# A change to a kernel

A Trainium2 kernel in raw Bass. Each change is traced through the code before it is run; then its result is given, and at the end why.

## The kernel

This version passes the check below. Parts that the changes do not touch are left out, as marked.

~~~python
from collections import namedtuple
from contextlib import ExitStack
import concourse.bass as bass
from concourse import mybir
F32 = mybir.dt.float32
BF16 = mybir.dt.bfloat16
I32 = mybir.dt.int32
ALU = mybir.AluOpType
ACT = mybir.ActivationFunctionType
AX_X = mybir.AxisListType.X
P = 128
D = 128
B = 8
T = 512
NT = T // P
N_STATE = 16
FF = 352
FQ = 16
FB = FF // FQ
KF = 3
HEADS_A = 16
DH_A = 64
GA = HEADS_A // 2
TAPS = 4
WIN = 2
ROOT_SCALE = 1.8348544414191587e-20
ROPE_ORDER = ((0, 0), (0, 1), (1, 0), (1, 1), (0, 2), (2, 0))
HEADS_B = 16
# ... lines 29 to 34 stand in the diff
         "bqk", "cos", "sin", "ones_dh")
LN_EPS = 1e-5
RMS_EPS = 1e-6
EXP_MASK = 0x7F800000
STEP = 2.0 ** 22
ROUND = 1.5 * STEP
ABOVE = 1.0 + 2.0 ** -21
def wait_apart(engine, w, sem, value):
    engine.wait_ge(sem, value)
    engine.sem_inc(w.passed, 1)
def named(**items):
    return namedtuple("Named", items)(*items.values())
class Stage:
    opened = {}
    def __init__(self, nc, name):
        self.opened[name] = self.opened.get(name, 0) + 1
        self.used = []
        self.nc, self.name, self.stack = nc, f"{name}{self.opened[name]}", ExitStack()
    def __enter__(self):
        return self
    def __exit__(self, *a):
        if a[0] is None and self.used:
            self.nc.clear_and_free_semaphores(self.used)
            self.nc.all_engine_barrier()
        self.stack.close()
    def sb(self, name, shape, dt=F32):
        return self.stack.enter_context(self.nc.sbuf_tensor(f"{self.name}_{name}", shape, dt))
    def ps(self, name, shape, dt=F32):
        return self.stack.enter_context(self.nc.psum_tensor(f"{self.name}_ps_{name}", shape, dt))
    def sems(self, names):
        found = {n: self.nc.alloc_semaphore(f"{self.name}_{n}") for n in names.split()}
        self.used += found.values()
        return named(**found)
# ... lines 68 to 78 left out
def pipeline_pairs(engine, step, number=B):
# ... lines 80 to 95 left out
def layernorm_stage(nc, name, w, src, dst, loading=False):
    HALF = B // 2
    with Stage(nc, name) as st:
# ... lines 99 to 103 left out
        s = st.sems("cent kept sq var lnv rstd vr vrr fine wide norm")
        with st.block() as block:
# ... lines 106 to 110 left out
            def _(pe):
                def center(n):
                    pe.wait_ge(s.kept, max(n - HALF - 1, 0))
                    pe.matmul(bps[n % (HALF + 2)][:, :], w.center[:, :], src[:, n, :], start=True, stop=True).then_inc(s.cent, 1)
# ... lines 115 to 119 left out
                def widen(k):
# ... lines 121 to 123 left out
                    for j in range(HALF):
                        rows = slice(32 * j, 32 * j + 32)
                        pe.matmul(wide[HALF * k + j][:, :], w.rowsel[rows, :], fine[k][rows, :], start=True, stop=True).then_inc(s.wide, 1)
# ... lines 127 to 135 left out
            def _(act):
# ... lines 137 to 140 left out
                def root(k):
# ... lines 142 to 144 left out
                    act.activation(rstd[k][:, :], lnv[k][:, :], ACT.Exp, scale=-0.5).then_inc(s.rstd, 1)
# ... lines 146 to 153 left out
            def _(dve):
# ... lines 155 to 164 left out
                def scale(n):
                    dve.wait_ge(s.wide, n + 1)
                    dve.tensor_tensor(dst[:, n, :], dst[:, n, :], wide[n][:, :], ALU.mult).then_inc(s.norm, 1)
# ... lines 168 to 173 left out
def store_output(nc, X, out):
    with Stage(nc, "store") as st:
        s = st.sems("y")
        with st.block() as block:
            @block.sync
            def _(sp):
                for b in range(0, B, 2):
                    sp.dma_start(out[:, b:b + 2, :], X[:, b:b + 2, :]).then_inc(s.y, 16)
                sp.wait_ge(s.y, 16 * B // 2)
def prepare_weights(nc, w, X):
    with Stage(nc, "prep") as st:
# ... lines 185 to 187 left out
        scale = st.sb("scale", [P, nblk])
# ... lines 189 to 196 left out
        s = st.sems("zero load x step quant prod copied tr trc act")
        with st.block() as block:
            @block.sync
            def _(sp):
                for k, dram in enumerate((w.gate_dram, w.up_dram)):
                    first = k * KF * P // FQ
# ... lines 203 to 215 left out
                def step(ins):
                    nonlocal n
                    n += 1
                    ins.then_inc(s.step, 1)
                    dve.wait_ge(s.step, n)
# ... lines 221 to 251 left out
            def _(pe):
# ... lines 253 to 257 left out
                for k in range(2):
                    for c in range(KF):
                        rows = min(P, FF - c * P)
                        src = q[0:rows, (k * KF + c) * P // FQ:(k * KF + c + 1) * P // FQ, :].rearrange("p a q -> p (a q)")
                        t = pe.transpose(tr[k][:, c * P:c * P + rows], src, w.ident[0:rows, 0:rows])
                    t.then_inc(s.tr, 1)
                for c in range(KF):
                    cols = min(P, FF - c * P)
                    a = (2 * KF * P + c * P) // FQ
                    src = q[:, a:a + cols // FQ, :].rearrange("p a q -> p (a q)")
# ... lines 268 to 278 left out
def ssm_stages(nc, w, X, XN):
    with Stage(nc, "ssm") as outer:
# ... lines 281 to 285 left out
        with Stage(nc, "ssmf") as st:
# ... lines 287 to 289 left out
            r1, mid, r2 = st.sb("r1", [96, T]), st.sb("mid", [96, T], BF16), st.sb("r2", [96, T])
# ... lines 291 to 294 left out
                    def step(n, h, last):
                        if n is not None:
                            pe.wait_ge(s.xst, n)
                            pe.matmul(xps[:, :], w.win[:, 0:P], XN[:, n, :], start=True, stop=True).then_inc(s.x, 1)
                            pe.wait_ge(s.sz, n)
                            pe.matmul(zps[:, :], w.win[:, P:2 * P], XN[:, n, :], start=True, stop=True).then_inc(s.z, 1)
                        if last is not None:
                            x = xs[1 - h]
                            pe.wait_ge(s.xs, last + 1)
                            pe.wait_ge(s.raw, last)
                            pe.matmul(rps[:, :], w.wx[:, :], x[:, :], start=True, stop=True).then_inc(s.r, 1)
                            pe.wait_ge(s.br1, last)
                            pe.matmul(bps[0:96, :], w.wbc[:, :], x[:, :], start=True, stop=True).then_inc(s.bc, 1)
                            pe.wait_ge(s.raw, last + 1)
                            pe.wait_ge(s.rl, last)
                            pe.matmul(dps[:, :], w.wdt[:, :], raw[:, :], start=True, stop=True).then_inc(s.proj, 1)
# ... lines 311 to 357 left out
        with Stage(nc, "ssmd") as st:
            HALVES = B // 2
            lw, neg = ([st.sb(f"{n}{k}", [P, 2, T]) for k in range(2)] for n in ("lw", "neg"))
            tps, masks = ([st.ps(f"{n}{k}", [P, 2, T]) for k in range(2)] for n in ("t", "mask"))
            s = st.sems("lw t1 t2 t3 neg mask fix delta dx")
            def pair(t, k):
# ... lines 364 to 401 left out
        with Stage(nc, "scan") as st:
# ... lines 403 to 407 left out
            yps, ops = st.ps("y", [P, T]), st.ps("out", [P, T])
# ... lines 409 to 414 left out
            with st.block() as block:
# ... lines 416 to 420 left out
                def _(pe):
                    pe.wait_ge(s.sel, 16)
                    def summed(m, p):
                        if p == 0:
                            pe.wait_ge(s.made, 3)
                            pe.wait_ge(s.ysum, m)
                        pe.wait_ge(s.hC, PAIRS * m + p + 1)
                        for j in range(2):
                            i = pe.matmul(yps[:, :], w.ident[:, :], hC[p % (BEHIND + 2)][:, j, :], start=(p == 0 and j == 0), stop=False)
                        if p == PAIRS - 1:
                            i = pe.matmul(yps[:, :], skip[:, :], XS[:, m, :], start=False, stop=True)
                        i.then_inc(s.sum, 1)
                    def project(m):
                        pe.wait_ge(s.gated, m + 1)
                        pe.wait_ge(s.kept, 3 * m)
                        pe.matmul(ops[:, :], wcent[:, :], DX[:, m, :], start=True, stop=False)
                        pe.matmul(ops[:, :], w.center[:, :], XN[:, m, :], start=False, stop=True).then_inc(s.out, 1)
                    def step(n, last):
                        for p in range(PAIRS):
                            if n is not None:
                                pe.wait_ge(s.scan, count(n, PAIRS, p - 1))
                                for j in range(2):
                                    m = pe.matmul(bps[p % 2][:, j, :], selbc[:, 2 * p + j, :], BC[:, n, :], start=True, stop=True)
                                m.then_inc(s.b, 1)
                                pe.wait_ge(s.csb, PAIRS * n + p)
                                for j in range(2):
                                    m = pe.matmul(cps[:, j, :], selbc[:, N_STATE + 2 * p + j, :], BC[:, n, :], start=True, stop=True)
                                m.then_inc(s.c, 1)
                            if p < BEHIND:
                                if last is not None:
                                    summed(last, PAIRS - BEHIND + p)
                            elif n is not None:
                                summed(n, p - BEHIND)
                            if last is not None and p == PAIRS - 3:
                                project(last)
# ... lines 456 to 459 left out
                    def step(n, last):
                        for p in range(PAIRS):
                            if n is not None:
                                wait_apart(act, w, s.scan, count(n, PAIRS, p - 1))
                                for j in range(2):
                                    k = 2 * p + j
                                    m = act.activation(dA[p % 2][:, j, 1:T], DL[:, n, 1:T], ACT.Exp, scale=w.decay[:, k:k + 1])
                                m.then_inc(s.dA, 1)
                                act.wait_ge(s.c, PAIRS * n + p + 1)
                                act.wait_ge(s.hC, count(n, PAIRS, p - 1))
                                act.activation(csb[p % 2][:, :, :], cps[:, :, :], ACT.Copy).then_inc(s.csb, 1)
                            if last is not None and p == BEHIND:
                                act.wait_ge(s.sum, PAIRS * last + PAIRS)
                                act.activation(DX[:, last, :], yps[:, :], ACT.Copy).then_inc(s.ysum, 1)
                            if last is not None and p == PAIRS - 2:
                                act.wait_ge(s.out, last + 1)
                                act.activation(DL[:, last, :], ops[:, :], ACT.Copy).then_inc(s.kept, 1)
                                act.activation(XS[:, last, :], ops[:, :], ACT.Square).then_inc(s.kept, 1)
                                act.activation(X[:, last, :], X[:, last, :], ACT.Identity, bias=w.ln_b).then_inc(s.kept, 1)
# ... lines 479 to 496 left out
                    def step(n, last):
                        for p in range(PAIRS):
                            if n is not None:
                                dve.wait_ge(s.b, PAIRS * n + p + 1)
                                dve.wait_ge(s.scan, count(n, PAIRS, p - 1))
                                dx = DX[:, n, :].rearrange("p (o t) -> p o t", o=1).broadcast_to([P, 2, T])
                                dve.tensor_tensor(bps[p % 2][:, :, :], dx, bps[p % 2][:, :, :], ALU.mult).then_inc(s.dBx, 1)
                                recur(n, p)
# ... lines 505 to 520 left out
        with Stage(nc, "ln_ssm") as st:
# ... lines 522 to 527 left out
            with st.block() as block:
                @block.tensor
                def _(pe):
# ... lines 531 to 534 left out
                    def widen(k):
                        pe.wait_ge(s.fine, k + 1)
                        for j in range(HALF):
                            rows = slice(32 * j, 32 * j + 32)
# ... lines 539 to 551 left out
                def _(dve):
# ... lines 553 to 559 left out
                    def scale(n):
# ... lines 561 to 572 left out
def ffn0_stages(nc, w, X):
# ... lines 574 to 577 left out
    with Stage(nc, "ffn") as outer:
        XQ = outer.sb("xq", [P, B, T])
        with Stage(nc, "fx") as st:
            TOK = 2 * NT
            NB = TOK * XB
            RING = 3
# ... lines 584 to 707 left out
        with Stage(nc, "fh") as st:
# ... lines 709 to 711 left out
            tps = [st.ps(f"t{k}", [P, KF, P]) for k in range(2)]
# ... lines 713 to 721 left out
            rows = "p e a q -> p e (a q)"
# ... lines 723 to 725 left out
            with st.block() as block:
                @block.tensor
                def _(pe):
# ... lines 729 to 740 left out
                    def turn(j):
                        pe.wait_ge(s.hq, j + 1)
                        pe.wait_ge(s.ht, max(2 * j - 2, 0))
                        for c in range(KF):
                            cols = min(P, FF - c * P)
                            i = pe.transpose(tps[j % 2][0:cols, c, :], hq[j % NT][:, c * P // FQ:(c * P + cols) // FQ, :].rearrange(flat), w.ident[:, :])
                        i.then_inc(s.t, 1)
# ... lines 748 to 774 left out
                    def turned(j):
                        m, t = divmod(j, NT)
                        act.wait_ge(s.t, j + 1)
                        act.wait_ge(s.y, max(m - 1, 0))
                        act.activation(HT[m % 2][:, 0:2, t * P:(t + 1) * P], tps[j % 2][:, 0:2, :], ACT.Copy).then_inc(s.ht, 1)
                        act.activation(HT[m % 2][0:FF - 2 * P, 2, t * P:(t + 1) * P], tps[j % 2][0:FF - 2 * P, 2, :], ACT.Copy).then_inc(s.ht, 1)
# ... lines 781 to 829 left out
                    def residual(m):
                        dve.wait_ge(s.y, m + 1)
                        dve.tensor_tensor(X[:, m, :], X[:, m, :], yps[m % 2][:, :], ALU.add).then_inc(s.x, 1)
# ... lines 833 to 858 left out
        V = st.sb("v", [P, NT, P + 1])
        AT = [st.sb(f"at{k}", [P, T - k * P]) for k in range(NT)]
        rs = st.sb("rs", [P, NT])
        ri = st.sb("ri", [P, NT])
# ... lines 863 to 866 left out
        tps = st.ps("t", [P, T])
        s = st.sems("ones xc u v uc vc a ac mask y rs ri yt t x")
        with st.block() as block:
            def turn(pe, i, t):
                pe.wait_ge(s.yt, NT * i + t + 1)
                pe.wait_ge(s.x, i)
                pe.transpose(tps[:, t * P:(t + 1) * P], YT[t % 2][:, :], w.ident[:, :]).then_inc(s.t, 1)
# ... lines 874 to 935 left out
def norm_ffn1_stage(nc, w, X, out=None):
    HALF = B // 2
    with Stage(nc, "sf") as st:
# ... lines 939 to 946 left out
        with st.block() as block:
            @block.tensor
            def _(pe):
# ... lines 950 to 958 left out
                def widen(k):
                    pe.wait_ge(s.fine, k + 1)
                    pe.wait_ge(s.scaled, HALF * k)
                    for j in range(HALF):
                        rows = slice(32 * j, 32 * j + 32)
# ... lines 964 to 1008 left out
            def _(dve):
# ... lines 1010 to 1016 left out
                def scale(n):
# ... lines 1018 to 1053 left out
def forget_gates(nc, w, XN, ncum_rows, held):
    with Stage(nc, "fg") as st:
        fps = st.ps("f", [P, T])
        ab, e, ln, mn, ng, cum, r1, r2, ones = (st.sb(n, [P, T]) for n in ("ab", "e", "ln", "mn", "ng", "cum", "r1", "r2", "ones"))
# ... lines 1058 to 1114 left out
def forget_units(nc, w, X, XN, ncum_rows, held):
    U = B * GA
    AHEAD = 4 * WIN
# ... lines 1118 to 1138 left out
    with Stage(nc, "fu") as st:
# ... lines 1140 to 1151 left out
        DS = st.sb("ds", [P, 2, T - P])
# ... lines 1153 to 1165 left out
        kvps, sps, mps = (st.ps(n, [P, 2, T]) for n in ("kv", "s", "m"))
# ... lines 1167 to 1204 left out
        with st.block() as block:
# ... lines 1206 to 1253 left out
            def _(pe):
                def scores(b, blocks):
                    k, q, cr = KN[b % 3], QN[b % 3], CR[b % 3]
                    for t, at in blocks:
                        for h in range(2):
                            pe.matmul(sps[:, h, at:at + T - t * P], k[head(h), t * P:(t + 1) * P], q[head(h), t * P:T], start=(at == 0), stop=False)
                    pe.wait_ge(s.rr, b + 1)
                    for t, at in blocks:
                        for h in range(2):
                            pe.matmul(sps[:, h, at:at + T - t * P], cr[head(h), t * P:(t + 1) * P], RR[head(h), t * P:T], start=False, stop=False)
                    for t, at in blocks:
                        for j in range(2):
                            for h in range(2):
                                m = pe.matmul(sps[:, h, at + 64 * j:at + 64 * j + 64], w.mask2[head(h), j, :], w.eye2[head(h), 0, 0:64], start=False, stop=(j == 1 and t == blocks[-1][0]))
                    m.then_inc(s.sc, 1)
# ... lines 1269 to 1281 left out
                def values(p):
                    for t, e in ((0, P0[p % 2]), (1, P13[:, :, 0:3 * P]), (3, P13[:, :, 3 * P:T]), (2, P2)):
                        for h in range(2):
                            m = pe.matmul(nps[head(h), t * P:T], VT[p % VR][:, t, head(h)], e[:, h, :], start=(t == 0), stop=(t == 2))
                    m.then_inc(s.pv, 1)
                def denominators(p, k, alone):
                    first, rest = P0[p % 2], DS
# ... lines 1289 to 1380 left out
            def _(act):
                act.wait_ge(held.loaded, 16 * (GA + 2))
                for i in range(-AHEAD, U + OUT + 1):
# ... lines 1384 to 1439 left out
                    if real(b):
# ... lines 1441 to 1443 left out
                        act.activation(P0[b % 2][:, :, :], sps[:, :, :], ACT.Exp).then_inc(s.ex, 1)
# ... lines 1445 to 1450 left out
                    if real(p):
                        act.wait_ge(s.pv, p + 1)
# ... lines 1453 to 1456 left out
                    if real(b):
                        act.wait_ge(s.sc, 3 * b + 2)
                        act.wait_ge(s.pv, b)
                        act.wait_ge(s.ds, b)
                        act.activation(P13[:, :, :], sps[:, :, :], ACT.Exp).then_inc(s.ex, 1)
# ... lines 1462 to 1468 left out
            def _(dve):
                def gate(c):
                    dve.wait_ge(s.tg, c + 1)
                    dve.scalar_tensor_tensor(SG[:, :], SG[:, :], 1.0, sps[:, 1, :], ALU.add, ALU.mult).then_inc(s.sg, 1)
# ... lines 1473 to 1477 left out
                def add(o):
                    dve.wait_ge(s.wo, o // 2 + 1)
                    dve.tensor_tensor(X[:, o // GA, :], X[:, o // GA, :], mps[:, 0, :], ALU.add).then_inc(s.x, 1)
                def means(v):
                    dve.wait_ge(s.dsq, 4 * (v + 1))
                    dve.wait_ge(s.msq, min(v + 5, U // WIN))
                    dve.scalar_tensor_tensor(MS[64:96, :], ssps[64:96, :], 1e-30, MS[64:96, :], ALU.add, ALU.add).then_inc(s.mso, 1)
                def begin(i):
                    j, r = (i - 1) // WIN + 3, slice(0, rows_of(*windows(i - 1)).stop)
                    dve.wait_ge(s.fold, folded(j + 1))
                    dve.wait_ge(s.r, j)
                    dve.tensor_scalar(ROOT[r, :].bitcast(I32), VAR[r, :].bitcast(I32), 1, 0x7fffffff, ALU.logical_shift_right, ALU.bitwise_xor).then_inc(s.bits, 1)
                    if j >= ENDING:
                        newton(dve, j, r)
                dve.wait_ge(held.loaded, 16 * (GA + 2))
                for i in range(-AHEAD, U + 1):
# ... lines 1494 to 1500 left out
                    if real(b):
# ... lines 1502 to 1505 left out
                        dve.tensor_copy(MHL[:, :, :, 3], nm[:, :, :]).then_inc(s.hi, 1)
                        dve.wait_ge(s.hi, b + 1)
                        dve.tensor_tensor(MHL[:, :, :, 4], nm[:, :, :], MHL[:, :, :, 3], ALU.subtract).then_inc(s.ml, 1)
# ... lines 1509 to 1535 left out
                    if real(u):
                        dve.wait_ge(s.rb, 64 * (u + 1))
                        dve.wait_ge(s.set, 4)
                        dve.wait_ge(s.sc, seen(u - 2, 3))
# ... lines 1540 to 1566 left out
            def _(pool):
# ... lines 1568 to 1573 left out
                for i in range(-AHEAD, U + OUT + 1):
                    d, p, c, u = i + AHEAD - 1, i - 1, i - OUT, i + 2
# ... lines 1576 to 1590 left out
                    if real(u):
                        pool.wait_ge(s.rb, 64 * (u + 1))
                        pool.wait_ge(s.sc, seen(u - 2, 3))
# ... lines 1594 to 1596 left out
                        pool.wait_ge(s.sg, c + 1)
                        pool.wait_ge(s.nc, c + 1)
                        pool.tensor_tensor(NUM[c % NR][:, :], NUM[c % NR][:, :], SG[:, :], ALU.mult).then_inc(s.gated, 1)
                    q, o = windows(i - 2) if i % WIN == 0 else (None, None)
                    if q is not None or o is not None:
                        j, r = (i - 2) // WIN + 3, slice(0, rows_of(q, o).stop)
                        if j < ENDING:
                            newton(pool, j, r)
def rope_attention_stages(nc, w, X, XN):
    parts_dram = nc.dram_tensor("rope_parts", (3, 2, P, B, T), BF16, kind="Internal").ap()
    with Stage(nc, "ra") as outer:
        V = outer.sb("v", [P, B, T])
        stack = [outer.sb(f"stack{n}", [64 + ROPE_ROWS, HEADS_B // 2, T], BF16) for n in "qk"]
        parts = [outer.sb(n, [P, 2, B, T], BF16) for n in ("hi", "mid", "lo")]
# ... lines 1611 to 1617 stand in the diff
            src = parts_dram[part, j, :, n, :].rearrange("(p e d) t -> e d p t", e=2, d=DH_B)
            for e in range(2):
                rows = slice(64 * e + DH_B * r, 64 * e + DH_B * r + DH_B)
                sp.dma_start(stack[j][rows, pairs, :], src[e][:, pairs, :]).then_inc(sem, 16)
def rope_project(nc, w, XN, V, parts_dram, stack, first, parts, un):
    with Stage(nc, "rp") as st:
        HI, MID, LO = parts
        SPLIT = B - LATE
        mains = [st.ps(f"a{k}", [P, 2, T]) for k in range(2)]
        comps, sums = st.ps("b", [P, 2, T]), st.ps("s", [P, 2, T])
        rb, rot, d1 = ([st.sb(f"{n}{k}", [P, 2, T]) for k in range(2)] for n in ("rb", "rot", "d1"))
        sq, cl, ln = (st.sb(n, [P, 2, T]) for n in ("sq", "cl", "ln"))
        s = st.sems("main comp v vc ra rb rot sq ss cl ln r un hi d1 mid lo put put0")
        def real(n):
            return 0 <= n < B
        with st.block() as block:
            @block.sync
            def _(sp):
                def put(n, sem):
                    for part, (done, tile) in enumerate(((s.hi, HI), (s.mid, MID), (s.lo, LO))):
                        sp.wait_ge(done, n + 1)
                        for j in range(2):
                            sp.dma_start(parts_dram[part, j, :, n, :], tile[:, j, n, :]).then_inc(sem, 16)
                put(0, s.put0)
                put(1, s.put)
                sp.wait_ge(s.put0, 16 * 6)
                load_stack(sp, stack, parts_dram, 0, slice(0, HEADS_B // 2), first)
                for n in range(2, SPLIT):
                    put(n, s.put)
                sp.wait_ge(s.put, 16 * 6 * (SPLIT - 1))
                sp.wait_ge(first, LOAD_FIRST)
            @block.tensor
            def _(pe):
                for i in range(B + 1):
                    n, last = i, i - 1
                    if real(n):
                        pe.wait_ge(s.rb, 2 * n)
                        for j in range(2):
                            m = pe.matmul(comps[:, j, :], w.qk1[:, 2 * j + 1, :], XN[:, n, :], start=True, stop=True)
# ... lines 1657 to 1663 left out
                    if real(n):
                        pe.wait_ge(s.un, max(n - 1, 0))
                        for j in range(2):
                            m = pe.matmul(mains[n % 2][:, j, :], w.qk1[:, 2 * j, :], XN[:, n, :], start=True, stop=True)
# ... lines 1668 to 1673 left out
            def _(dve):
                for i in range(B + 2):
                    n, last, older = i, i - 1, i - 2
                    if real(older):
                        dve.wait_ge(s.r, older + 1)
                        dve.wait_ge(s.d1, max(older - 1, 0))
                        dve.tensor_tensor(un[older % 2][:, :, :], rot[older % 2][:, :, :], mains[older % 2][:, :, :], ALU.mult).then_inc(s.un, 1)
# ... lines 1681 to 1689 left out
                    if real(n):
# ... lines 1691 to 1696 left out
                        dve.wait_ge(s.un, max(n - 1, 0))
# ... lines 1698 to 1700 left out
            def _(act):
                act.preload_act_table_set("natural_log_exp_and_others")
                for i in range(B + 2):
# ... lines 1704 to 1708 left out
                    if 0 <= older < SPLIT:
                        act.wait_ge(s.un, older + 1)
                        act.activation(HI[:, :, older, :], un[older % 2][:, :, :], ACT.Copy).then_inc(s.hi, 1)
                    if real(last):
                        act.wait_ge(s.cl, last + 1)
                        act.activation(ln[:, :, :], cl[:, :, :], ACT.Ln, scale=2.0 ** 30).then_inc(s.ln, 1)
                        act.wait_ge(s.ln, last + 1)
                        act.wait_ge(s.rot, last + 1)
                        act.activation(mains[last % 2][:, :, :], ln[:, :, :], ACT.Exp, scale=-0.5, bias=w.half30[:, 0:1]).then_inc(s.r, 1)
                    if real(n):
                        act.wait_ge(s.v, n + 1)
                        act.activation(V[:, n, :], sums[:, 0, :], ACT.Copy).then_inc(s.vc, 1)
                    if 0 <= older < SPLIT:
                        act.wait_ge(s.d1, older + 1)
                        act.activation(MID[:, :, older, :], d1[older % 2][:, :, :], ACT.Copy).then_inc(s.mid, 1)
            @block.gpsimd
            def _(pool):
                for n in range(SPLIT):
                    pool.wait_ge(s.hi, n + 1)
                    pool.tensor_tensor(d1[n % 2][:, :, :], un[n % 2][:, :, :], HI[:, :, n, :], ALU.subtract).then_inc(s.d1, 1)
# ... lines 1729 to 1744 stand in the diff
        otc = st.sb("otc", [P, T])
        RING = 3
        sps = [st.ps(f"s{k}", [P, 2, T]) for k in range(RING)]
        ops = st.ps("o", [P, T])
# ... lines 1749 to 1824 stand in the diff
                def turn_back(n):
                    pe.wait_ge(s.ot, GROUPS * n + GROUPS)
                    pe.wait_ge(s.x, n)
                    for t in range(NT):
                        m = pe.transpose(fps[:, t * P:(t + 1) * P], ot[:, t, :, :].rearrange("p a b -> p (a b)"), w.ident[:, :])
                    m.then_inc(s.t2, 1)
# ... lines 1831 to 1905 stand in the diff
        X = st.sb("X", [P, B, T])
        XN = st.sb("XN", [P, B, T])
        tiles = {}
        loads = []
        def tile(name, dt=F32, dram=None):
            src = d[dram or name]
            t = st.sb(name, list(src.shape), dt)
            idx = tuple(slice(None) for _ in src.shape)
            tiles[name] = t
            loads.append((src, t[idx]))
        for name in EARLY + LATER:
            tile(name, BF16 if name in ("pick", "eye2", "mask2", "past2", "identb") else F32)
        for name, shape in (("u0", [P, P]), ("vo0", [P, P]), ("bias1", [P, 1]), ("gate", [P, FF]), ("up", [P, FF]), ("down", [P, KF, P]),
# ... lines 1919 to 1922 left out
        sems = st.sems("early loaded passed")
        w = named(
            **tiles, early=sems.early, loaded=sems.loaded, passed=sems.passed, early_count=len(EARLY), early_loads=loads[:len(EARLY)], loads=loads[len(EARLY):], xT_dram=d["xT"], eps_ln=eps_ln, eps_rms=eps_rms, one=one, half30=half30, below_round=below_round, at_round=at_round, least=least, ln_b=vecs[:, 8:9],
# ... lines 1926 to 1928 left out
        prepare_weights(nc, w, X)
        steps = [
            lambda: layernorm_stage(nc, "ln1", w, X, XN, loading=True), lambda: ssm_stages(nc, w, X, XN),
            lambda: None, lambda: ffn0_stages(nc, w, X),
            lambda: layernorm_stage(nc, "ln3", w, X, XN), lambda: linear_attention_stage(nc, w, X, XN),
            lambda: None, lambda: ffn0_stages(nc, w, X),
            lambda: layernorm_stage(nc, "ln5", w, X, XN), lambda: forgetting_attention_stages(nc, w, X, XN),
            lambda: None, lambda: norm_ffn1_stage(nc, w, X),
            lambda: layernorm_stage(nc, "ln7", w, X, XN), lambda: rope_attention_stages(nc, w, X, XN),
            lambda: None, lambda: norm_ffn1_stage(nc, w, X, out),
        ]
        lo, hi = stop if isinstance(stop, tuple) else (0, stop)
        for f in steps[lo:hi]:
            f()
        if hi < len(steps):
            store_output(nc, X, out)
def constants():
# ... lines 1946 to 1948 left out
    rows = np.where(np.arange(P) % 32 == 0, 1.0, 0.0)[:, None]
    c = {"ones_mean": np.full((P, P), 1.0 / D, np.float32), "center": (eye - 1.0 / D).astype(np.float32),
         "rowsel": (rows * np.ones((1, P))).astype(np.float32), "ident": eye, "identb": eye.astype(bf), "neg": np.full((P, P), -1.0, np.float32)}
    head, low = np.arange(P) // DH_A, np.arange(P) % DH_A
# ... lines 1953 to 2026 left out
~~~

## The check

Each version is built for the chip and then run in the instruction-level simulator with its race detector on. The run must end, and the outputs must be finite and agree with the reference within bounds. A version can fail by a data race, a semaphore race, a deadlock, NaN or inf, wrong values, a read of memory that it has not written, or a refusal by the build. The simulator fills memory that was never written with NaN and refuses most reads of bytes that still belong to an earlier tile. The race detector takes semaphore waits and drains, with what follows from them, as order. Queue order serves between TensorE's matmuls and transposes, except in the row-tile case below; on another engine it does not order a compute instruction's write after an earlier compute instruction's read, whatever the distance. It also counts as data races, when nothing orders them, two engines on one PSUM bank and 32-partition quadrant, reads included; two matmuls from different row tiles of one tiling mode into one bank and quadrant; and two Pool instructions in which different Q7 cores both read or both write the same 16 partitions, the cores being counted from each operand's start partition. A wait on an engine's compute instruction covers its earlier compute instructions. Most reads of SBUF or PSUM bytes last written under another tensor's name are refused, padding included.

## Change 1, to the kernel above

~~~diff
--- before.py
+++ after.py
@@ -29,6 +29,7 @@
 DH_B = D // HEADS_B
 ROPE_ROWS = len(ROPE_ORDER) * DH_B
 LATE = 2
+EXP_D, EXP_A, EXP_B, EXP_G, EXP_E, EXP_C = 9.557909280388952, -16.7478739225984, 247.29594496008946, 17499.974169242923, -28150.28595142394, 4.583029329376204e-05
 LOAD_FIRST = 16 * 4 * len(ROPE_ORDER)
 EARLY = ("vecs", "wk0", "wq0", "wv0", "wo0T", "outT", "alog", "ffnT", "ident", "center", "ones_mean", "rowsel")
 LATER = ("rowgain", "win", "wx", "wbc", "wdt", "wout", "neg", "wf", "selq", "selk", "selo", "seld", "pick", "eye2", "mask2", "past2", "identb", "qk1", "v1",
@@ -1611,7 +1612,7 @@
         un = [outer.sb(f"un{k}", [P, 2, T]) for k in range(2)]
         first = outer.sems("first").first
         rope_project(nc, w, XN, V, parts_dram, stack, first, parts, un)
-        rope_attend(nc, w, X, V, parts_dram, stack, first, parts, un)
+        rope_attend(nc, w, X, XN, V, parts_dram, stack, first, parts, un)
 def load_stack(sp, stack, parts_dram, n, pairs, sem):
     for r, (kp, qp) in enumerate(ROPE_ORDER):
         for j, part in ((0, qp), (1, kp)):
@@ -1729,16 +1730,20 @@
                     pool.wait_ge(s.mid, n + 1)
                     pool.tensor_tensor(LO[:, :, n, :], d1[n % 2][:, :, :], MID[:, :, n, :], ALU.subtract).then_inc(s.lo, 1)
                 pool.wait_ge(s.lo, SPLIT)
-def rope_attend(nc, w, X, V, parts_dram, stack, first, parts, un):
+def rope_attend(nc, w, X, XN, V, parts_dram, stack, first, parts, un):
     ROWS = ROPE_ROWS
     PAIRS = HEADS_B // 2
     GROUPS = HEADS_B // 4
     STEPS = GROUPS * NT
     U = 2 * STEPS
+    SLOTS = GROUPS * B
+    AHEAD = 3
     LOAD = 16 * 4 * len(ROPE_ORDER)
     with Stage(nc, "rt") as st:
-        va = st.sb("va", [P, NT, HEADS_B, 32])
-        pr = [[st.sb(f"p{k}{j}", [P, 2, T]) for j in range(2)] for k in range(2)]
+        va = [st.sb(f"va{k}", [P, NT, HEADS_B, 32]) for k in range(2)]
+        pr = [[st.sb(f"p{k}{j}", [P, 2, T]) for j in range(2)] for k in range(3)]
+        pd = [[st.sb(f"d{k}{j}", [P, 2, T]) for j in range(2)] for k in range(2)]
+        z, y, *rest = (XN[:, 2 * k:2 * k + 2, :] for k in range(2 + LATE))
         osb = st.sb("osb", [P, T])
         ri = st.sb("ri", [P, NT, 4, 1])
         ot = st.sb("ot", [P, NT, HEADS_B, DH_B])
@@ -1749,76 +1754,98 @@
         fps = st.ps("f", [P, T])
         tps = fps[:, :].rearrange("p (t a b) -> p t a b", t=NT, a=4)
         HI, MID, LO = parts
-        rest = [st.sb(f"rest{k}", [P, 2, T]) for k in range(LATE)]
         late = range(B - LATE, B)
-        s = st.sems("hi rest mid lo put ones low high va sc exp pv osb t ri ot t2 otc f x")
-        def batches(step):
-            for n in range(B + 1):
-                step(n if n < B else None, n - 1 if n else None)
+        s = st.sems("hi rest mid lo put ones low high va sc exp z y q r fin pv osb t ri ot t2 otc f x")
+        def slots(step):
+            for g in range(SLOTS + 2):
+                step(g, g < SLOTS)
+        def unit(g, t, i):
+            return 2 * (NT * g + t) + i
+        def exps(g, t):
+            return 7 * g + (2 * t + 1 if t else 1)
+        def summed(g, t):
+            return NT * g + (t - 1) % NT + 1
         with st.block() as block:
             @block.sync
             def _(sp):
-                def step(n, last):
-                    if n is None:
-                        return
-                    if n == 0:
+                for n in range(1, B):
+                    if n == 2:
                         for k, m in enumerate(late):
                             for part, (done, tile) in enumerate(((s.hi, HI), (s.mid, MID), (s.lo, LO))):
                                 sp.wait_ge(done, k + 1)
                                 for j in range(2):
                                     sp.dma_start(parts_dram[part, j, :, m, :], tile[:, j, m, :]).then_inc(s.put, 16)
-                        return
                     if n == late[0]:
                         sp.wait_ge(s.put, 16 * 6 * LATE)
                     for half in range(2):
                         sp.wait_ge(s.sc, U * n + (half - 1) * U // 2)
                         pairs = slice(half * PAIRS // 2, (half + 1) * PAIRS // 2)
                         load_stack(sp, stack, parts_dram, n, pairs, (s.low, s.high)[half])
-                batches(step)
                 sp.wait_ge(s.low, LOAD * (B - 1))
                 sp.wait_ge(s.high, LOAD * (B - 1))
             @block.gpsimd
             def _(pool):
-                pool.memset(va[:, :, :, :], 1.0).then_inc(s.ones, 1)
-                pool.wait_ge(s.ones, 1)
-                for i in range(B):
-                    pool.wait_ge(s.pv, STEPS * i)
+                def ones(k):
+                    pool.memset(va[k][:, :, :, :], 1.0).then_inc(s.ones, 1)
+                def widened(n):
+                    pool.wait_ge(s.ones, n % 2 + 1)
+                    pool.wait_ge(s.pv, max(STEPS * (n - 1), 0))
                     for t in range(NT):
-                        src = V[:, i, t * P:(t + 1) * P].rearrange("p (h c) -> p h c", c=DH_B)
-                        pool.tensor_copy(va[:, t, :, 0:DH_B], src).then_inc(s.va, 1)
-                    if i == 0:
-                        for k, m in enumerate(late):
-                            pool.wait_ge(s.hi, k + 1)
-                            pool.tensor_tensor(rest[k][:, :, :], un[m % 2][:, :, :], HI[:, :, m, :], ALU.subtract).then_inc(s.rest, 1)
-                        for k, m in enumerate(late):
-                            pool.wait_ge(s.mid, k + 1)
-                            pool.tensor_tensor(LO[:, :, m, :], rest[k][:, :, :], MID[:, :, m, :], ALU.subtract).then_inc(s.lo, 1)
+                        src = V[:, n, t * P:(t + 1) * P].rearrange("p (h c) -> p h c", c=DH_B)
+                        pool.tensor_copy(va[n % 2][:, t, :, 0:DH_B], src).then_inc(s.va, 1)
+                def finish(g):
+                    pool.wait_ge(s.r, g + 1)
+                    pool.tensor_scalar(pd[g % 2][1][:, :, :], pd[g % 2][1][:, :, :], EXP_E, EXP_C, ALU.add, ALU.mult).then_inc(s.fin, 1)
+                ones(0)
+                widened(0)
+                ones(1)
+                for g in range(SLOTS):
+                    finish(g)
+                    n, q4 = divmod(g, GROUPS)
+                    if q4 == 1 and n + 1 < B:
+                        widened(n + 1)
+                    if g in (1, 2):
+                        k, m = g - 1, late[g - 1]
+                        pool.wait_ge(s.hi, k + 1)
+                        pool.tensor_tensor(rest[k][:, :, :], un[m % 2][:, :, :], HI[:, :, m, :], ALU.subtract).then_inc(s.rest, 1)
+                    if g in (3, 4):
+                        k, m = g - 3, late[g - 3]
+                        pool.wait_ge(s.mid, k + 1)
+                        pool.tensor_tensor(LO[:, :, m, :], rest[k][:, :, :], MID[:, :, m, :], ALU.subtract).then_inc(s.lo, 1)
                 pool.wait_ge(s.va, NT * B)
                 pool.wait_ge(s.lo, LATE)
             @block.tensor
             def _(pe):
-                def scores(n, k, i):
-                    q4, t = divmod(k, NT)
-                    u = U * n + 2 * k + i
-                    pe.wait_ge(s.exp, max(u - RING + 1, 0))
+                def scores(g, t, i):
+                    u = unit(g, t, i)
+                    if u >= RING:
+                        g0, t0, i0 = (u - RING) // (2 * NT), (u - RING) // 2 % NT, (u - RING) % 2
+                        if (t0, i0) == (0, 1):
+                            pe.wait_ge(s.z, g0 + 1)
+                        else:
+                            pe.wait_ge(s.exp, exps(g0, t0) - (i0 == 0 and t0 > 0))
                     for e in range(2):
                         rows = slice(64 * e, 64 * e + ROWS)
-                        m = pe.matmul(sps[u % RING][:, e, :], stack[1][rows, 2 * q4 + i, t * P:(t + 1) * P], stack[0][rows, 2 * q4 + i, :], start=True, stop=True)
+                        pair = 2 * (g % GROUPS) + i
+                        m = pe.matmul(sps[u % RING][:, e, :], stack[1][rows, pair, t * P:(t + 1) * P], stack[0][rows, pair, :], start=True, stop=True)
                     m.then_inc(s.sc, 1)
-                def values(n, k):
-                    q4, t = divmod(k, NT)
-                    pe.wait_ge(s.exp, U * n + 2 * k + 2)
+                def values(g, t):
+                    n, q4 = divmod(g, GROUPS)
+                    pe.wait_ge(s.exp, exps(g, t))
+                    if t == 1:
+                        pe.wait_ge(s.osb, g)
+                        pe.wait_ge(s.va, NT * n + NT)
                     if t == 0:
-                        pe.wait_ge(s.osb, GROUPS * n + q4)
-                        pe.wait_ge(s.va, NT * n + NT)
+                        pe.wait_ge(s.fin, g + 1)
+                    p = pd[g % 2] if t == 0 else pr[t - 1]
                     for j in range(4):
-                        m = pe.matmul(ops[32 * j:32 * j + 32, :], va[:, t, 4 * q4 + j, :], pr[k % 2][j // 2][:, j % 2, :], start=(t == 0), stop=(t == NT - 1))
+                        m = pe.matmul(ops[32 * j:32 * j + 32, :], va[n % 2][:, t, 4 * q4 + j, :], p[j // 2][:, j % 2, :], start=(t == 1), stop=(t == 0))
                     m.then_inc(s.pv, 1)
-                def turn(n, q4):
-                    pe.wait_ge(s.osb, GROUPS * n + q4 + 1)
-                    pe.wait_ge(s.ot, GROUPS * n + q4)
-                    if q4 == 0:
-                        pe.wait_ge(s.x, n)
+                def turn(g):
+                    pe.wait_ge(s.osb, g + 1)
+                    pe.wait_ge(s.ot, g)
+                    if g % GROUPS == 0:
+                        pe.wait_ge(s.x, g // GROUPS)
                     for t in range(NT):
                         m = pe.transpose(tps[:, t, :, :].rearrange("p a b -> p (a b)"), osb[:, t * P:(t + 1) * P], w.ident[:, :])
                     m.then_inc(s.t, 1)
@@ -1831,75 +1858,96 @@
                 def project(n):
                     pe.wait_ge(s.otc, n + 1)
                     pe.matmul(fps[:, :], w.outT[:, :], otc[:, :], start=True, stop=True).then_inc(s.f, 1)
-                def step(n, last):
-                    for k in range(STEPS if n is not None else 8):
-                        if n is not None:
-                            if k % (STEPS // 2) == 0 and n:
-                                pe.wait_ge(s.high if k else s.low, LOAD * n)
-                            scores(n, k, 0)
-                        if n is not None and k >= 2:
-                            values(n, k - 2)
-                        elif last is not None and k < 2:
-                            values(last, STEPS - 2 + k)
-                        if n is not None:
-                            scores(n, k, 1)
-                            if k >= 7 and k % NT == 3:
-                                turn(n, k // NT - 1)
-                        if last is not None:
-                            if k == 3:
-                                turn(last, GROUPS - 1)
-                            elif k == 5:
-                                turn_back(last)
-                            elif k == 6:
-                                project(last)
-                batches(step)
+                def step(g, on):
+                    n, q4 = divmod(g, GROUPS)
+                    for t in range(NT):
+                        if on:
+                            if n and t == 0 and q4 % 2 == 0:
+                                pe.wait_ge(s.high if q4 else s.low, LOAD * n)
+                            scores(g, t, 0)
+                        k = NT * g + t - AHEAD
+                        if 0 <= k < NT * SLOTS:
+                            values(k // NT, (k + 1) % NT)
+                        if on:
+                            scores(g, t, 1)
+                        if t == 0 and 0 <= g - 2 < SLOTS:
+                            turn(g - 2)
+                        if g >= 5 and (g - 5) % GROUPS == 0:
+                            if t == 2:
+                                turn_back((g - 5) // GROUPS)
+                            if t == 3:
+                                project((g - 5) // GROUPS)
+                slots(step)
             @block.scalar
             def _(act):
-                def step(n, last):
-                    for u in range(U if n is not None else 0):
-                        k, i = divmod(u, 2)
-                        act.wait_ge(s.sc, U * n + u + 1)
-                        act.wait_ge(s.pv, max(STEPS * n + k - 1, 0))
-                        act.activation(pr[k % 2][i][:, :, :], sps[(U * n + u) % RING][:, :, :], ACT.Exp, scale=DH_B ** -0.5).then_inc(s.exp, 1)
-                batches(step)
+                for g in range(SLOTS):
+                    for t in range(NT):
+                        for i in range(2 if t else 1):
+                            act.wait_ge(s.sc, unit(g, t, i) + 1)
+                            act.wait_ge(s.pv, summed(g - 1, t) if t and g else summed(g - 2, 0) if g > 1 and not t else 0)
+                            p = pr[t - 1][i] if t else pd[g % 2][0]
+                            act.activation(p[:, :, :], sps[unit(g, t, i) % RING][:, :, :], ACT.Exp, scale=DH_B ** -0.5).then_inc(s.exp, 1)
             @block.vector
             def _(dve):
-                for m in late:
-                    dve.tensor_copy(HI[:, :, m, :], un[m % 2][:, :, :]).then_inc(s.hi, 1)
-                for k, m in enumerate(late):
+                def begin(g):
+                    u = unit(g, 0, 1)
+                    dve.wait_ge(s.sc, u + 1)
+                    dve.wait_ge(s.r, g)
+                    dve.tensor_scalar(z[:, :, :], sps[u % RING][:, :, :], EXP_D, None, ALU.add).then_inc(s.z, 1)
+                    dve.wait_ge(s.z, g + 1)
+                    dve.scalar_tensor_tensor(y[:, :, :], z[:, :, :], EXP_A, z[:, :, :], ALU.add, ALU.mult).then_inc(s.y, 1)
+                def middle(g):
+                    dve.wait_ge(s.y, g + 1)
+                    dve.scalar_tensor_tensor(y[:, :, :], y[:, :, :], EXP_B, y[:, :, :], ALU.add, ALU.mult).then_inc(s.q, 1)
+                def end(g):
+                    dve.wait_ge(s.q, g + 1)
+                    dve.wait_ge(s.pv, summed(g - 2, 0) if g > 1 else 0)
+                    dve.scalar_tensor_tensor(pd[g % 2][1][:, :, :], y[:, :, :], EXP_G, z[:, :, :], ALU.add, ALU.mult).then_inc(s.r, 1)
+                def take(g):
+                    dve.wait_ge(s.pv, NT * g + NT)
+                    dve.wait_ge(s.t, g)
+                    dve.tensor_copy(osb[:, :], ops[:, :]).then_inc(s.osb, 1)
+                def norm(g):
+                    n, q4 = divmod(g, GROUPS)
+                    dve.wait_ge(s.t, g + 1)
+                    dve.wait_ge(s.ot, g)
+                    dve.reciprocal(ri[:, :, :, :], tps[:, :, :, DH_B:DH_B + 1]).then_inc(s.ri, 1)
+                    dve.wait_ge(s.ri, g + 1)
+                    dve.wait_ge(s.t2, n)
+                    dve.tensor_tensor(ot[:, :, 4 * q4:4 * q4 + 4, :], tps[:, :, :, 0:DH_B], ri[:, :, :, :].broadcast_to([P, NT, 4, DH_B]), ALU.mult).then_inc(s.ot, 1)
+                def turned(n):
+                    dve.wait_ge(s.t2, n + 1)
+                    dve.wait_ge(s.f, n)
+                    dve.tensor_copy(otc[:, :], fps[:, :]).then_inc(s.otc, 1)
+                def residual(n):
+                    dve.wait_ge(s.f, n + 1)
+                    dve.scalar_tensor_tensor(X[:, n, :], fps[:, :], w.bias1[:, 0:1], X[:, n, :], ALU.add, ALU.add).then_inc(s.x, 1)
+                def high(k):
+                    dve.tensor_copy(HI[:, :, late[k], :], un[late[k] % 2][:, :, :]).then_inc(s.hi, 1)
+                def mid(k):
                     dve.wait_ge(s.rest, k + 1)
-                    dve.tensor_copy(MID[:, :, m, :], rest[k][:, :, :]).then_inc(s.mid, 1)
-                def take(m, q4):
-                    n = GROUPS * m + q4
-                    dve.wait_ge(s.pv, STEPS * m + NT * q4 + NT)
-                    dve.wait_ge(s.t, n)
-                    dve.tensor_copy(osb[:, :], ops[:, :]).then_inc(s.osb, 1)
-                def norm(m, q4):
-                    n = GROUPS * m + q4
-                    dve.wait_ge(s.t, n + 1)
-                    dve.wait_ge(s.ot, n)
-                    dve.reciprocal(ri[:, :, :, :], tps[:, :, :, DH_B:DH_B + 1]).then_inc(s.ri, 1)
-                    dve.wait_ge(s.ri, n + 1)
-                    dve.wait_ge(s.t2, m)
-                    dve.tensor_tensor(ot[:, :, 4 * q4:4 * q4 + 4, :], tps[:, :, :, 0:DH_B], ri[:, :, :, :].broadcast_to([P, NT, 4, DH_B]), ALU.mult).then_inc(s.ot, 1)
-                def step(n, last):
-                    if last is not None:
-                        take(last, GROUPS - 1)
-                        norm(last, GROUPS - 1)
-                        dve.wait_ge(s.t2, last + 1)
-                        dve.wait_ge(s.f, last)
-                        dve.tensor_copy(otc[:, :], fps[:, :]).then_inc(s.otc, 1)
-                    if n is not None:
-                        take(n, 0)
-                    if last is not None:
-                        dve.wait_ge(s.f, last + 1)
-                        dve.scalar_tensor_tensor(X[:, last, :], fps[:, :], w.bias1[:, 0:1], X[:, last, :], ALU.add, ALU.add).then_inc(s.x, 1)
-                    if n is not None:
-                        norm(n, 0)
-                        for q4 in range(1, GROUPS - 1):
-                            take(n, q4)
-                            norm(n, q4)
-                batches(step)
+                    dve.tensor_copy(MID[:, :, late[k], :], rest[k][:, :, :]).then_inc(s.mid, 1)
+                def step(g, on):
+                    closing = g >= 5 and (g - 5) % GROUPS == 0
+                    if on:
+                        begin(g)
+                    if 0 <= g - 2 < SLOTS:
+                        norm(g - 2)
+                    if on:
+                        middle(g)
+                    if closing:
+                        turned((g - 5) // GROUPS)
+                    if on:
+                        end(g)
+                    if 0 <= g - 1 < SLOTS:
+                        take(g - 1)
+                    if closing:
+                        residual((g - 5) // GROUPS)
+                    if g in (0, 1):
+                        high(g)
+                    if g in (2, 3):
+                        mid(g - 2)
+                slots(step)
 def hybrid_kernel(nc, d, out, stop=99):
     Stage.opened.clear()
     with Stage(nc, "w") as st:
~~~

### Trace

1. Hunks in order.
 - Constants EXP_D to EXP_C are new.
 - `rope_attend` receives XN.
 - `va` becomes two tiles, `pr` three pairs, and `pd` two pairs is new. `z`, `y` and `rest` are views of XN, and the old `rest` tiles go.
 - Semaphores z, y, q, r, fin are added.
 - SP: a plain loop over n = 1..7, with the late puts at n == 2.
 - Pool: memsets and copies per buffer, plus `finish(g)` in place on `pd`.
 - PE: slots g = 0..33, value order t = 1,2,3,0, and values run AHEAD = 3 behind.
 - ACT: seven Exps per slot.
 - DVE: a polynomial for (t=0, i=1), with take, norm, turned and residual moved.

2. XN views. k = 0..3 gives z = XN[:,0:2], y = XN[:,2:4], rest = XN[:,4:6] and XN[:,6:8]. Do they overlap, or is XN still live? The slices are disjoint. The last readers are the `rp` matmuls, and `Stage.__exit__` runs `all_engine_barrier()` before `rt`. The following steps in `steps` take `(nc, w, X)` or `(nc, w, X, out)` only. Every view is written before it is read, and the tensor name stays XN's.

3. Polynomial. Order is (in0 + scalar) * in1. At s=0: z=9.5579, y=-68.72, y2=(178.57)(-68.72)=-12272, (5228.1)(9.5579)=49970, minus 28150.3 = 21819.5, times C = 1.0000. At s=1: 1.42412 against exp(0.35355)=1.42412. At s=-1: 0.70219, matching. At s=4 it gives 4.100 against 4.113, and at s=-8 it is negative. So it is exact to fp32 level only for |s| up to about 1. Are scores in that range? `ln` takes `scale=2.0 ** 30` after a tile `cl`, and the Exp that reads `ln` takes a bias named `half30`, which suits an L2 norm with a tiny clamp, giving |q·k| ≤ 1. The lines that form `cl` and `ones_dh` are left out, so this is not closed by print. The fit itself has the width of that range.

4. Operand legality. `tensor_scalar(z, sps[...], EXP_D, None, ALU.add)` has one PSUM input on DVE. The three `scalar_tensor_tensor` calls have SBUF inputs starting at partition 0. Pool's `tensor_scalar` on `pd` is SBUF only, from partition 0, so each core keeps its own partitions. The Trainium skill's PSUM page bars Pool from PSUM, and no Pool operand lies there.

5. PSUM: sps is 3 tiles of 2 banks, plus ops and fps, 8 banks as before. ops is now opened by `start=(t == 1)` and closed by `stop=(t == 0)`. k=0 gives t=1, k=3 gives t=0, k=4 gives (1,1). Each column tile has its own quadrant, so the flags hold.

6. Ring. u=8g+4 reuses 8g+1, whose reader is DVE: `pe.wait_ge(s.z, g0 + 1)`. u=8g+3 reuses 8g (t0=0,i0=0): exps(g,0)=7g+1, the first Exp of the slot. u=8g+5 reuses (1,0): 7g+3-1=7g+2, the second. u=8g+10 reuses 8g+7 (3,1): 7g+7. All correct.

7. ACT reuse. For t>0, `summed(g-1,t)`: t=1 gives 4(g-1)+1, t=3 gives 4(g-1)+3, which are the positions of those values. For t=0, summed(g-2,0)=4(g-1), the last value of g-2, whose pd has the same parity. g=0 and g=1 give 0 where the buffer is fresh.

8. DVE and Pool chain. begin(g) waits r≥g, so end(g-1) has read z and y. y is written after z≥g+1, middle waits y≥g+1, end waits q≥g+1. pd[g%2][1] is written after pv≥4(g-1), and that value waited for fin, so Pool's earlier write is covered. Pool waits r≥g+1, and PE's t=0 waits fin≥g+1 and exps(g,0). No gap.

9. va. widened(0) waits ones≥1 and widened(1) waits ones≥2, after the second memset. widened(n) waits pv≥16(n-1), i.e. sample n-2 finished, the last reader of the same buffer. PE waits `s.va, NT * n + NT` at t==1, the first value of each group.

10. fps. turn(g-2) at slot g, t=0; turn_back(n) and project(n) at slot 4n+5, t=2 and t=3. turn_back waits ot≥4n+4, so norm(4n+3) has read tps. turned(n) copies fps before project, which waits otc. turn(4n+4) at slot 4n+6 waits x≥n+1, i.e. residual(n). Writing `ot` for g=4n+4 waits t2≥n+1. osb is rewritten only after s.t≥g.

11. Does any cycle form? Middle slot g=9, n=1. DVE: begin(9) needs sc≥74, PE slot 9 t=0; norm(7) needs turn(7), same place, which needs take(7) from DVE slot 8. turned(1) needs t2 at PE slot 9 t=2, which needs z≥10 (begin(9) issued), fin≥9 (Pool finish(8), from DVE slot 8) and ot≥8 (norm(7)). Then end(9), then take(8) needs pv≥36, values(8,0) at t=2. PE t=3: values(9,1) needs osb≥9, take(8), which precedes residual. project needs otc≥2, from turned. residual then finds f. No cycle.

12. First slots with the late parts. DVE high(0) at g=0, high(1) at g=1. Pool finish(1), widened(1), rest(0); DVE mid(0) at g=2 finds it. Pool rest(1) at g=2, DVE mid(1) at g=3. Pool LO at g=3 and g=4. Group 4 needs only the n=1 low load, which SP issues at sc≥16, before the n==2 puts. The puts total 12·16=192 = `16 * 6 * LATE`, waited for at n=6.

13. Stack reuse. n=1: sc≥16 frees pairs 0..3 (groups 0,1) and sc≥32 frees 4..7. PE waits low at q4=0 and high at q4=2, each LOAD=384=24·16. The next low batch starts only after sc≥48, past PE's wait, so no mixed count.

14. Last trips. Slot 32: values(31,2),(31,3),(31,0), take(31), turn(30). Slot 33: turn(31), norm(31), turn_back(7), project(7), residual(7). k=128 is excluded. Every batch is finished.

15. Space. X, XN, V, stacks are 16 KiB each, parts 48, un 8: 120 KiB. rt: va 16, pr 24, pd 16, osb, ot, otc 2 each, ri 64 B: about 62 KiB. That is 182 KiB of roughly 208 KiB by the Trainium skill's SBUF page. The weights must fit in about 26 KiB. Their shapes are mostly left out, so the total cannot be formed, and this stays a real risk.

16. Weighing. Ordering, counts and slots all close. What remains is a possible build refusal over space and, less so, a score range wider than the fit. The riskiest new access is DVE's read of sps for (t=0,i=1) against PE's reuse, closed by `pe.wait_ge(s.z, g0 + 1)`. The forecast is a pass.

Verdict before the run: it passes the check (chance of passing: 77 in 100).

### Result

The version passed the check.

## Why change 1 passed

A near version deadlocked:

~~~text
DeadlockException: Deadlock detected!
simulate(): machine quiescent with 8 timeline(s) still parked — deadlock:
  Core 0: PL waits for DVE, DVE waits for PE, PE waits for SP, SP waits for PL.
  The program has branches, so an instruction said to be still to come may never run.
  Core 0: PL is stuck at I-24589 (TensorScalarPtr, kernel.py:1799): rt1_r (Sem118) is 4 and must be >= 5. DVE I-27223 (TensorScalarPtr, kernel.py:1906) would add 1, but comes 9 instructions after I-27209, where DVE is stuck; 27 more instructions would add to it.
[cut]
~~~

From that version to this one:

~~~diff
--- before.py
+++ after.py
@@ -1769,6 +1769,6 @@
             @block.sync
             def _(sp):
-                for n in range(B):
-                    if n == 0:
+                for n in range(1, B):
+                    if n == 2:
                         for k, m in enumerate(late):
                             for part, (done, tile) in enumerate(((s.hi, HI), (s.mid, MID), (s.lo, LO))):
@@ -1776,5 +1776,4 @@
                                 for j in range(2):
                                     sp.dma_start(parts_dram[part, j, :, m, :], tile[:, j, m, :]).then_inc(s.put, 16)
-                        continue
                     if n == late[0]:
                         sp.wait_ge(s.put, 16 * 6 * LATE)
~~~

The tightest place is the order on SP between the late `put`s and the first stack reload. The late parts end in `sp.wait_ge(done, k + 1)` on `s.lo`, up to 2. Pool raises `s.lo` to 2 only at g = 4, after `finish(4)`, which waits r ≥ 5. `end(4)` gives r = 5, but `begin(4)` first needs sc ≥ 34. PE can issue those scores only after `pe.wait_ge(s.high if q4 else s.low, LOAD * n)`, that is low ≥ 384, filled by SP's n = 1 load.

In the near version SP did the puts at `n == 0`, before any load. The message shows the ring: PL waits for DVE, DVE for PE, PE for SP, SP for PL, with `rt1_r` at 4 and needed ≥ 5. It does not print the waits of SP, PE and DVE; they are likely `s.lo` ≥ 2, `s.low` ≥ 384 and `s.sc` ≥ 34.

`range(1, B)` with `if n == 2:` issues both halves of n = 1 first, needing only sc ≥ 16 and sc ≥ 32, which groups 0 to 3 supply from the stack already loaded. Slot 4 then runs and `s.lo` reaches 2. The n = 2 loads, held behind the puts, are needed only at slot 8. The deciding rule comes from the code: a queue stops at its first unmet wait.

On a chip. No chip run of this version is shown, and a pass in the simulator leaves that open.

The trace in hindsight. The forecast was right. Step 12 decided it: the n = 1 load goes out at sc ≥ 16 "before the n==2 puts", while `LO` comes from Pool at g = 3 and 4. It did not spell out the ring that the other order closes, and step 16 named the `sps` reuse as the riskiest access instead. Step 3 left the score range open and step 15 the space, both on left-out lines. The pass settles that the build finds room and that the fit meets the bounds on the tested inputs; the range on other inputs is not run.

To carry over. When work is spread over later trips of several engines, check every queue that waits for its last piece: whatever stands behind that wait must not be needed by the trips that produce the piece.
